# A change to a kernel

A Trainium2 kernel in raw Bass. Each change is traced through the code before it is run; then its result is given, and at the end why.

## The inputs

The reference program's inputs, by name, type and shape:

~~~text
x: float32 [2500, 256]
src: int32 [40000]
dst: int32 [40000]
edge_weight: float32 [40000]
L0_gnn_W0: float32 [256, 256]
L0_gnn_al0: float32 [8, 32]
L0_gnn_ar0: float32 [8, 32]
L0_gnn_b0: float32 [256]
L0_gnn_W1: float32 [256, 256]
L0_gnn_al1: float32 [8, 32]
L0_gnn_ar1: float32 [8, 32]
L0_gnn_b1: float32 [256]
L2_gnn_wn0: float32 [256, 512]
L2_gnn_wr0: float32 [256, 512]
L2_gnn_b0: float32 [512]
L2_gnn_wn1: float32 [512, 256]
L2_gnn_wr1: float32 [512, 256]
L2_gnn_b1: float32 [256]
L2_gnn_wn2: float32 [256, 128]
L2_gnn_wr2: float32 [256, 128]
L2_gnn_b2: float32 [128]
L2_gnn_dw0: float32 [128, 256]
L2_gnn_db0: float32 [256]
L2_gnn_dw1: float32 [256, 512]
L2_gnn_db1: float32 [512]
L2_gnn_dw2: float32 [512, 256]
L2_gnn_db2: float32 [256]
L3_gnn_W: float32 [4, 256, 64]
L3_gnn_a: float32 [4, 1, 128]
~~~

## The kernel

This version passes the check below. Parts that the changes do not touch are left out, as marked.

~~~python
import concourse.bass as bass
from concourse import mybir
from contextlib import ExitStack
P = 128
N = 2500
E = 40000
D = 256
NT = (N + P - 1) // P
NP = NT * P
LAST = N - (NT - 1) * P
NCH = (E + P - 1) // P
NG = (NCH + P - 1) // P
CENTRE = NP // 2
FAR = 1.0e6
BIG = float(2 ** 60)
# ... lines 16 to 22 stand in the diff
    def __init__(self, eng, sem):
        self.eng, self.sem, self.base, self.n = eng, sem, 0, 0
    def __call__(self, ins):
        ins.then_inc(self.sem, 1)
        self.n += 1
        return ins
    def wait(self):
        self.eng.wait_ge(self.sem, self.base + self.n)
    def begin(self, i, per):
        self.start, self.per = self.base + self.n, per
        self.base, self.n = self.start + i * per, 0
    def end(self, trips):
        assert self.n == self.per, (self.n, self.per)
        self.base, self.n = self.start + trips * self.per, 0
def build(nc, x, src, dst, ew, gat0, gat1, sage, dec, gat3, out):
    f32, f16, bf16, i32 = mybir.dt.float32, mybir.dt.float16, mybir.dt.bfloat16, mybir.dt.int32
    ALU, ACT, AX = mybir.AluOpType, mybir.ActivationFunctionType, mybir.AxisListType
    ds = bass.ds
    top = ExitStack()
    with top:
        def sb(name, shape, dt, ctx=top):
            return ctx.enter_context(nc.sbuf_tensor(name, shape, dt))
        names = [0]
        used = []
        class Phase(ExitStack):
            def sb(self, name, shape, dt):
                names[0] += 1
                return self.enter_context(nc.sbuf_tensor(f"{name}_{names[0]}", shape, dt))
# ... lines 51 to 53 left out
            def sem(self, name):
                names[0] += 1
                handle = nc.alloc_semaphore(f"{name}_{names[0]}")
                self.callback(lambda: used.append(handle))
                return handle
# ... lines 59 to 65 left out
        C = sb("C", [P, NT * NP], f16)
        HB = sb("HB", [P, NT * 264], f32)
        R = sb("R", [P, NT * 528], f32)
        Rh = R[:, :].bitcast(f16)
        ident = sb("ident", [P, P], f32)
        ident16 = sb("ident16", [P, P], f16)
# ... lines 72 to 74 left out
        XB = R[:, 0:NT * D]
# ... lines 76 to 78 left out
        wd = nc.dram_tensor("wd", [D * D, 1], f32, kind="Internal").ap()
        xd = nc.dram_tensor("xd", [P, NT * D], f32, kind="Internal").ap()
        rowd = nc.dram_tensor("rowd", [8, NP], f32, kind="Internal").ap()
# ... lines 82 to 92 left out
        def hold(eng, sem, value):
            eng.wait_ge(sem, value)
            eng.sem_inc(dum, 1)
        def chunk(value, most):
            return nc.s_assert_within(value, 0, most, skip_runtime_bounds_check_because=
                                      "a range of chunks starts below NCH and is at most NCH or four chunks long")
        def rows_in(eng, dest, dram, sem):
            eng.dma_start(dest[:, 0:(NT - 1) * D].rearrange("p (t f) -> p t f", f=D),
                          dram[0:(NT - 1) * P, :].rearrange("(t p) f -> p t f", p=P)).then_inc(sem, 16)
            eng.dma_start(dest[0:LAST, (NT - 1) * D:NT * D], dram[(NT - 1) * P:N, :]).then_inc(sem, 16)
        with Phase() as ph:
            raw = [ph.sb(f"raw{i}", [P, NG * P], dt) for i, dt in enumerate((i32, i32, f32))]
# ... lines 105 to 119 left out
            s_xz, s_set, s_in, s_rf, s_t, s_ev, s_lohi, s_all, s_iota, s_z, s_st, s_v = (
                ph.sem(n) for n in ("xz", "set", "in", "rf", "t", "ev", "lohi", "all", "iota", "z", "st", "v"))
# ... lines 122 to 148 left out
            def _(sp):
                sp.wait_ge(s_set, 4)
                full = NCH - 1 - (NG - 1) * P
                for q, a in enumerate((src, dst, ew)):
# ... lines 153 to 157 left out
                    sp.dma_start(raw[q][full:full + 1, (NG - 1) * P:(NG - 1) * P + E - (NCH - 1) * P],
                                 a[(NCH - 1) * P:E].rearrange("(c j) -> c j", c=1)).then_inc(s_in, 16)
                sp.dma_start(wd.rearrange("(p c) a -> p (c a)", p=P), zero[:, :]).then_inc(s_st, 16)
# ... lines 161 to 175 left out
            def _(v):
                ch = Chain(v, s_v)
# ... lines 178 to 240 left out
                ch(v.tensor_tensor(fours, lh[:, 1, :], first, ALU.subtract))
# ... lines 242 to 258 left out
                ch(v.tensor_tensor(table[:, 2 * NT:3 * NT], acc, row[:, 4, :], ALU.subtract))
# ... lines 260 to 264 left out
                ch(v.tensor_tensor(row[:, 5, 2:3], whi, wlo, ALU.subtract))
# ... lines 266 to 271 left out
        with Phase() as ph:
            node16 = ph.sb("node16", [P, NP], f16)
            ohs = ph.sb("ohs", [P, 4, NP], f16)
            ohd = ph.sb("ohd", [P, 4, P], f16)
# ... lines 276 to 280 left out
            s_c, s_oh, s_used, s_out, s_same, s_late, s_abs, s_kdone = (
                ph.sem(n) for n in ("c", "oh", "used", "out", "same", "late", "abs", "kd"))
            s_key = [ph.sem(f"key{w}") for w in range(2)]
            s_x = ph.sem("x")
# ... lines 285 to 288 left out
            bank = lambda b, side: acc[:, b + NB * (side == 1 and b in OWN), :]
            DR = (NCH + 4 * NT - 1) // (4 * NT)
            @block.gpsimd
            def _(g):
                g.iota(node16[:, :], pattern=[[1, NP]], base=-CENTRE, channel_multiplier=0,
# ... lines 294 to 299 left out
                with g.Fori(0, NT * DR // 2) as j:
                    for w in range(2):
# ... lines 302 to 304 left out
                        g.tensor_tensor(same[:, w, :, :], keyr[:, w, :, :],
                                        keyT[:, ds(i * 4, 4)].unsqueeze(2).to_broadcast([P, 4, P]),
                                        ALU.subtract).then_inc(s_same, 1)
# ... lines 308 to 321 left out
            def _(a):
                a.sem_inc(s_late, 8)
                a.sem_inc(s_kdone, 2)
                with a.Fori(0, NT // 2) as half:
                    for side in range(2):
                        t = half * 2 + side
                        fours = a.value_load(table[0:1, ds(t + NT, 1)], min_val=2, max_val=NCH)
                        before = a.value_load(table[0:1, ds(t + 2 * NT, 1)], min_val=0, max_val=NT * NCH)
                        for r in range(DR):
# ... lines 331 to 336 left out
                            for u in range(4):
                                a.activation(same[:, r % 2, u, :], junk[:, u, :], ACT.Relu, bias=1.0, scale=-1.0,
                                             accum_out=late[:, ds(n * 4 + u, 1)]).then_inc(s_late, 1)
                        hold(a, s_used, (before + fours) * 4 + 4)
                        for b in SHARED + OWN:
                            dest = C[:, :].rearrange("p (s d) -> p s d", d=NP)[:, b * PERBANK:(b + 1) * PERBANK, ds(t * P, P)]
                            a.activation(dest, bank(b, side).rearrange("p (s d) -> p s d", d=P), ACT.Copy).then_inc(s_out, 1)
# ... lines 344 to 359 left out
            def _(pe):
                pe.sem_inc(s_used, 4)
                pe.sem_inc(s_out, NB + 1)
                with pe.Fori(0, NT // 2) as half:
                    for side in range(2):
                        t = half * 2 + side
                        fours = pe.value_load(table[0:1, ds(t + NT, 1)], min_val=2, max_val=NCH)
                        before = pe.value_load(table[0:1, ds(t + 2 * NT, 1)], min_val=0, max_val=NT * NCH)
                        def four(i, opening):
                            for u in range(4):
                                pe.wait_ge(s_oh, (before + i) * 8 + u * 2 + 2)
                                for s in range(NT):
                                    b, q = divmod(s, PERBANK)
                                    first_ = opening and u == 0 and q == 0
                                    if first_ and b in [OWN[0]] + SHARED:
                                        pe.wait_ge(s_out, t * NB + 1 + (b in SHARED and 1 + SHARED.index(b)))
                                    m = pe.matmul(bank(b, side)[:, q * P:(q + 1) * P], ohs[:, u, s * P:(s + 1) * P],
                                                  ohd[:, u, :], start=first_, stop=True, skip_group_check=True)
# ... lines 378 to 381 left out
        with Phase() as ph:
            s_w = ph.sem("w")
# ... lines 384 to 388 left out
        X2 = R[:, NT * D:2 * NT * D]
        def skewed(eng, first, step, last):
            first(0, 0)
            with eng.Fori(0, (NT - 2) // 6) as i:
# ... lines 393 to 398 left out
        def norm_memory(ph):
            return {**{n: ph.sb(n, [P, w * NT], f32) for n, w in (("st", 6), ("mv", 2), ("sd", 1), ("nmr", 1))},
                    **{n: ph.sem(n) for n in ("s_add", "s_bn", "s_mv", "s_sd", "s_rs")}}
# ... lines 402 to 428 left out
        def attention(gat, nh, dh, split, norm, sgn, AB, scatter):
            K = D // P
            W2 = D + 2 * nh
            ABv = AB[:, 0:NT * 2 * nh].rearrange("p (t c) -> p t c", c=2 * nh)
            with Phase() as ph:
# ... lines 434 to 438 left out
                rT = ph.sb("rT", [nh, NP], f32)
# ... lines 440 to 442 left out
                psR = [ph.ps(f"psR{u}", [nh, P]) for u in range(2)]
                s_w, s_wx, s_xn, s_T, s_xT, s_M, s_out, s_v, s_rd = (
                    ph.sem(n) for n in ("w", "wx", "xn", "T", "xT", "M", "out", "v", "rd"))
                block = ph.enter_context(nc.Block())
                @block.sync
                def _(sp):
                    if split:
                        for h in range(nh):
# ... lines 451 to 461 left out
                    sp.dma_start(rowd[0:nh, :], rT[:, :]).then_inc(s_rd, 16)
                    sp.wait_ge(s_rd, 16)
                @block.vector
                def _(v):
                    ch = Chain(v, s_v)
                    v.wait_ge(s_w, 16 * (3 * nh if split else 3))
# ... lines 468 to 471 left out
                    for k in range(K):
                        for j in range(2):
                            last = v.tensor_reduce(Wx[:, k, D + j * nh:D + (j + 1) * nh],
# ... lines 475 to 481 left out
                    def turned(t, u):
                        hold(v, s_T, t + 3)
                        hold(v, s_M, t + 1)
                        v.tensor_copy(xT[:, u, :], psT[u][:, :]).then_inc(s_xT, 1)
                    def result(t, u):
                        hold(v, s_M, t + 3)
                        v.tensor_copy(AB[:, ds(t * 2 * nh, 2 * nh)], psH[u][:, D:W2]).then_inc(s_out, 1)
# ... lines 489 to 492 left out
                    def step(t, before, u):
                        turned(t, u)
                        result(before, 1 - u)
                    skewed(v, turned, step, result)
                @block.scalar
                def _(a):
                    if norm:
                        norm_scalar(a, m_)
                    with a.Fori(0, NT // 2) as i:
                        for u in range(2):
                            t = i * 2 + u
                            hold(a, s_T, t + 1)
                            if norm:
                                a.activation(xn[:, u, :], XB[:, ds(t * D, D)], ACT.Relu, bias=m_["nmr"][:, ds(t, 1)],
                                             scale=m_["sd"][:, ds(t, 1)]).then_inc(s_xn, 1)
                            else:
                                a.activation(xn[:, u, :], HB[:, ds(t * D, D)], ACT.Copy).then_inc(s_xn, 1)
                @block.tensor
                def _(pe):
                    pe.sem_inc(s_T, 2)
                    pe.sem_inc(s_M, 2)
# ... lines 514 to 518 left out
                            m = pe.transpose(psT[u][:, k * P:(k + 1) * P], xn[:, u, k * P:(k + 1) * P], ident[:, :])
                        m.then_inc(s_T, 1)
                    def product(t, u):
                        hold(pe, s_xT, t + 3)
                        hold(pe, s_out, t * 4 + 4)
                        for k in range(K):
                            pe.matmul(psH[u][:, :], xT[:, u, k * P:(k + 1) * P], Wx[:, k, :], start=k == 0, stop=k == K - 1)
                        for k in range(K):
                            m = pe.matmul(psR[u][:, :], Wx[:, k, D + nh:W2], xT[:, u, k * P:(k + 1) * P],
                                          start=k == 0, stop=k == K - 1)
                        m.then_inc(s_M, 1)
                    def step(t, before, u):
                        turn(t, u)
                        product(before, 1 - u)
                    skewed(pe, turn, step, product)
            cw = dh + 1
            S2 = nh * 2 * cw
            UV = Rh[:, 0:NT * 2 * S2].rearrange("p (t l c) -> p t l c", l=2, c=S2)
            VP = HB[:, :].bitcast(f16)[:, 0:NT * S2].rearrange("p (t l c) -> p t l c", l=2, c=S2 // 2)
            TH = NT * nh
            heads = Phase()
            with heads as hp:
# ... lines 541 to 546 stand in the diff
                    tt2 = ph.sb("tt2", [P, TH], f32)
                    top1, most = ph.sb("top1", [P, nh + 1], f32), ph.sb("most", [P, nh + 1], f32)
                    kap = ph.sb("kap", [P, 1], f32)
                    F = ph.sb("F", [P, 2, S2], f32)
                    s_vp, s_v, s_top, s_all, s_e, s_ex, s_fac, s_F, s_FV, s_hi, s_lo = (
                        ph.sem(n) for n in ("vp", "v", "top", "all", "e", "ex", "fac", "F", "FV", "hi", "lo"))
                    block = ph.enter_context(nc.Block())
                    th = lambda q: q[:, :].rearrange("p (t h) -> p t h", h=nh)
                    cv, rv = ABv[:, :, 0:nh], ABv[:, :, nh:2 * nh]
                    def side(eng, t, u, w, q, s_done):
                        Fv = F[:, u, :].rearrange("p (h w c) -> p h w c", w=2, c=cw)
                        Ht = HB[:, ds(t * D, D)].rearrange("p (h d) -> p h d", d=dh)
                        qt = q[:, ds(t * nh, nh)].unsqueeze(2)
                        hold(eng, s_lo, t + 1)
                        eng.tensor_tensor(Fv[:, :, w, 0:dh], Ht, qt.to_broadcast([P, nh, dh]), ALU.mult).then_inc(s_done, 1)
                        eng.tensor_copy(Fv[:, :, w, dh:cw], qt).then_inc(s_done, 1)
                    @block.gpsimd
                    def _(g):
                        g.wait_ge(s_top, 1)
                        g.partition_all_reduce(most[:, :], top1[:, :], P, bass.bass_isa.ReduceOp.max).then_inc(s_all, 1)
                        g.wait_ge(s_fac, 1)
                        with g.Fori(0, NT // 2) as i:
                            for u in range(2):
                                side(g, i * 2 + u, u, 1, V, s_FV)
                    @block.vector
                    def _(v):
                        ch = Chain(v, s_v)
                        ch(v.tensor_scalar(th(XC), cv, float(sgn), None, ALU.mult))
                        ch(v.tensor_scalar(th(cB), cv, BIG, None, ALU.mult))
                        if not split:
                            ch(v.tensor_scalar(th(cN), cv, -BIG, None, ALU.mult))
                        ch(v.tensor_reduce(top1[:, nh:nh + 1], hmax[:, :], AX.X, ALU.max))
                        ch.wait()
                        ch(v.tensor_scalar(XC[:, TH - nh:TH], XC[:, TH - nh:TH], padneg[:, 0:1], None, ALU.add))
                        ch.wait()
                        ch(v.tensor_reduce(top1[:, 0:nh], XC[:, :].rearrange("p (t h) -> p h t", h=nh), AX.X, ALU.max))
                        ch.wait()
                        v.sem_inc(s_top, 1)
                        v.wait_ge(s_all, 1)
                        A = most[:, 0:nh].unsqueeze(1).to_broadcast([P, NT, nh])
                        ch(v.tensor_tensor(th(XC), th(XC), A, ALU.subtract))
                        ch(v.tensor_tensor(th(tt), rv, A, ALU.add if sgn > 0 else ALU.subtract))
                        ch(v.tensor_scalar(kap[:, :], most[:, nh:nh + 1], 1.0, None, ALU.max))
                        ch.wait()
                        if sgn > 0:
                            ch(v.tensor_scalar(tt2[:, :], tt[:, :], -(1 - SLOPE), 0.0, ALU.mult, ALU.min))
                            ch.wait()
                            ch(v.tensor_scalar(tt[:, :], tt[:, :], 1 - SLOPE, 0.0, ALU.mult, ALU.min))
                        else:
                            ch(v.tensor_scalar(tt2[:, :], tt[:, :], 1 - SLOPE, 0.0, ALU.mult, ALU.max))
                            ch.wait()
                            ch(v.tensor_scalar(tt[:, :], tt[:, :], -(1 - SLOPE), 0.0, ALU.mult, ALU.max))
                            ch.wait()
                            ch(v.tensor_scalar(tt2[:, :], tt2[:, :], 80.0, None, ALU.min))
                            ch(v.tensor_scalar(tt[:, :], tt[:, :], 80.0, None, ALU.min))
                        ch(v.reciprocal(kap[:, :], kap[:, :]))
                        ch.wait()
                        v.tensor_scalar(kap[:, :], kap[:, :], TOP * LO, None, ALU.mult).then_inc(s_e, 1)
                        v.wait_ge(s_ex, 4)
# ... lines 606 to 611 stand in the diff
                            hold(v, s_hi, t + 1)
                            v.scalar_tensor_tensor(UV[:, ds(t, 1), 1, :], UV[:, ds(t, 1), 0, :], -LO,
                                                   F[:, u, :].unsqueeze(1), ALU.mult, ALU.add).then_inc(s_lo, 1)
                        def step(t, before, u):
                            side(v, t, u, 0, U, s_F)
                            low(before, 1 - u)
                        skewed(v, lambda t, u: side(v, t, u, 0, U, s_F), step, low)
                    @block.scalar
                    def _(a):
                        a.wait_ge(s_e, 1)
                        a.activation(U[:, :], XC[:, :], ACT.Exp).then_inc(s_ex, 1)
                        a.activation(V[:, :], XC[:, :], ACT.Exp, scale=SLOPE).then_inc(s_ex, 1)
                        a.activation(F1[:, :], tt[:, :], ACT.Exp).then_inc(s_ex, 1)
                        a.activation(F2[:, :], tt2[:, :], ACT.Exp).then_inc(s_ex, 1)
                        def high(t, u):
                            hold(a, s_F, t * 2 + 2)
                            hold(a, s_FV, t * 2 + 2)
                            a.activation(UV[:, ds(t, 1), 0, :], F[:, u, :].unsqueeze(1), ACT.Copy,
                                         scale=1 / LO).then_inc(s_hi, 1)
                        def plain(t, u):
                            if not split:
                                hold(a, s_lo, t + 3)
                                uv = Rh[:, ds(t * 2 * S2, 2 * S2)].rearrange("p (l h w c) -> p l h w c", l=2, w=2, c=cw)
                                vp = HB[:, :].bitcast(f16)[:, ds(t * S2, S2)].rearrange("p (l h c) -> p l h c", l=2, c=cw)
                                a.activation(vp, uv[:, :, :, 1], ACT.Copy, scale=-1.0).then_inc(s_vp, 1)
                        def step(t, before, u):
# ... lines 638 to 643 stand in the diff
                RG = 10
                NB = (RG + 2) // 3
                SG = 4
                on_act = [[s for s in range(NT) if split or s % SG < SG - 1 or (p, s) in MORE_ON_ACT] for p in range(PARTS)]
                compared = lambda h, p, s: (h * sum(map(len, on_act)) + sum(map(len, on_act[:p])) +
                                            sum(q < s for q in on_act[p]))
                assert RG == TP * (2 if split else 1)
                with Phase() as ph:
                    rows = ph.sb("rows", [P, 2, W], f32)
                    Rm = ph.sb("Rm", [P, SG, W], bf16)
                    M = ph.sb("M", [P, SG, W], f16)
                    Mn = ph.sb("Mn", [P, SG, W], f16) if split else None
                    tl = ph.sb("tl", [P, RG, cw if split else 2 * cw], f32)
                    stash = None if split else ph.sb("stash", [P, TP, dh], f32)
                    q1 = ph.sb("q1", [P, TP, cw], f32)
                    rec = ph.sb("rec", [P, TP], f32)
                    if scatter:
                        wi, wv = ([ph.sb(f"{n}{w}", [P, 1], dt) for w in range(2)] for n, dt in (("wi", i32), ("wv", f32)))
# ... lines 662 to 669 stand in the diff
                    def banks(b, l):
# ... lines 671 to 681 stand in the diff
                        hold(eng, s_row[p % 2], (h * (PARTS // 2) + p // 2 + 1) * 16)
                    def parts_in_order(eng, steps, rest):
                        def body(h, opening):
                            for p in range(PARTS):
                                landed(eng, h, p)
                                steps(h, p, 0, SG)
                                before = (h, p - 1) if p else None if opening else (h - 1, PARTS - 1)
                                rest(h, p, before)
                        body(0, True)
                        return body
                    @block.scalar
                    def _(a):
# ... lines 694 to 701 stand in the diff
                            q = h * PARTS + p
                            hold(a, s_P, (q + 1) * NT + SG)
                            hold(a, s_E, q + 2)
                            for r, n, part in banks(p % 2, 1):
                                ins = a.activation(tl[:, r:r + n, :], part, ACT.Copy, scale=1 / LO)
                            ins.then_inc(s_tl, 1)
                        def rest(h, p, before):
                            if before:
                                evacuate(*before)
                            steps(h, p, SG, NT)
                        body = parts_in_order(a, steps, rest)
                        with a.Fori(1, nh) as h:
                            body(h, False)
# ... lines 715 to 728 stand in the diff
                                g, u = (h * PARTS + p) * NT + s, s % SG
                                Cs = C[:, s * NP + p * W:s * NP + (p + 1) * W]
# ... lines 731 to 747 stand in the diff
                            factor = lambda Fq: Fq[:, :].rearrange("p (t h) -> p t h", h=nh)[
                                :, p * TP:(p + 1) * TP, ds(h, 1)].to_broadcast([P, TP, cw])
                            xu, xv = (tl[:, 0:TP, :], tl[:, TP:2 * TP, :]) if split else (tl[:, :, 0:cw], tl[:, :, cw:2 * cw])
                            room = HB[:, 0:NT * nh * cw] if split else R[:, :]
                            room = room.rearrange("p (t c) -> p t c", t=NT)
                            held = not split and p == 0
                            o = stash[:, :, :] if held else room[:, p * TP:(p + 1) * TP, ds(h * cw, dh)]
                            def add():
                                hold(v, s_tl, q + 1)
                                for r, n, part in banks(p % 2, 0):
                                    ch(v.tensor_tensor(tl[:, r:r + n, :], part, tl[:, r:r + n, :], ALU.add))
                            def scale():
                                ch.wait()
                                ch(v.tensor_tensor(xv, xv, factor(F2), ALU.mult))
                                ch(v.tensor_tensor(q1[:, :, :], xu, factor(F1), ALU.mult))
                            def both():
                                ch.wait()
                                v.tensor_tensor(q1[:, :, :], q1[:, :, :], xv, ALU.add).then_inc(s_E, 1)
                            def weight():
                                hold(v, s_E, q + 3)
                                ch(v.tensor_scalar(rec[:, :], q1[:, :, dh], 1e-30, None, ALU.max))
# ... lines 769 to 771 left out
                            def mean():
                                ch.wait()
                                ch(v.tensor_tensor(o, q1[:, :, 0:dh], rec[:, :].unsqueeze(2).to_broadcast([P, TP, dh]),
                                                   ALU.mult))
                            def unstash():
                                ch.wait()
                                ch(v.tensor_copy(room[:, 0:TP, ds(h * cw, dh)], stash[:, :, :]))
                            stages = [add, scale, both, weight, inverse, mean]
                            return stages, [unstash] if not split and p == 1 else []
                        def rest(h, p, before):
                            stages, last = evacuation(*before) if before else ([], [])
                            steps(h, p, SG, NT, stages + last)
                        body = parts_in_order(v, steps, rest)
                        with v.Fori(1, nh) as h:
                            ch.begin(h - 1, PARTS * (NB + 5) + (0 if split else 1))
                            body(h, False)
                            ch.end(nh - 1)
                        stages, last = evacuation(nh - 1, PARTS - 1)
                        for stage in stages + last:
                            stage()
                    @block.tensor
                    def _(pe):
                        pe.sem_inc(s_P, SG)
                        with pe.Fori(0, nh) as h:
                            for p in range(PARTS):
# ... lines 797 to 810 stand in the diff
                                                          VP[:, s, :, ds(h * cw, cw)], start=False, stop=True,
                                                          skip_group_check=True)
                                    m.then_inc(s_P, 1)
                    if scatter:
                        @block.gpsimd
                        def _(g):
                            lo = g.value_load(table[0:1, 3 * NT:3 * NT + 1], min_val=0, max_val=NCH - 1)
                            n = g.value_load(table[0:1, 3 * NT + 1:3 * NT + 2], min_val=1, max_val=(NCH + 3) // 4)
                            def write(i, w, c, opening):
                                g.tensor_copy(wi[w][:, :], widx[:, ds(c, 1)]).then_inc(s_wc, 1)
                                g.tensor_copy(wv[w][:, :], ewT[:, ds(c, 1)]).then_inc(s_wc, 1)
                                if not opening:
                                    hold(g, s_wd, i * 16)
                                hold(g, s_wc, i * 2 + 2)
                                g.indirect_dma_start(out=wd[:, :], out_offset=bass.IndirectOffsetOnAxis(ap=wi[w][:, :], axis=0),
                                                     in_=wv[w][:, :], in_offset=None, bounds_check=D * D - 1,
                                                     oob_is_err=False).then_inc(s_wd, 16)
                            write(0, 0, lo, True)
                            write(1, 1, chunk(lo + 1, NG * P - 1), False)
                            with g.Fori(1, n * 2) as i:
                                for w in range(2):
                                    write(i * 2 + w, w, chunk(lo + i * 2 + w, NG * P - 1), False)
                            hold(g, s_wd, n * 64)
        def elu(source, dest, bias_dram, nh, twice, around=None, residual=None):
            cw = D // nh + 1
# ... lines 836 to 838 left out
            with Phase() as ph:
                bias = ph.sb("bias", [P, D], f32)
                e = ph.sb("e", [P, 2, BW], f32)
                s_b, s_v, s_in, s_e, s_ee, s_o = (ph.sem(n) for n in ("b", "v", "in", "e", "ee", "o"))
# ... lines 843 to 850 left out
                if around:
                    around(ph, block, s_in, lambda i: (s_o, order.index((i, rounds - 1)) + 1))
                @block.vector
                def _(v):
                    if bias_dram is not None:
                        v.wait_ge(s_b, 16)
                    def take(n):
                        i, w = order[n]
                        if w == 0:
                            yh = y(i).rearrange("p (t h c) -> p t h c", c=cw - 1, h=nh)
                            room = source.rearrange("p (t c) -> p t c", t=NT)[:, i * TB:(i + 1) * TB, 0:nh * cw]
                            src_ = room.rearrange("p t (h c) -> p t h c", c=cw)[:, :, :, 0:cw - 1]
                            for j in range(TB):
                                if bias_dram is not None:
                                    v.tensor_tensor(yh[:, j], src_[:, j], bias[:, :].rearrange("p (h c) -> p h c", c=cw - 1),
# ... lines 866 to 869 left out
                        else:
                            v.wait_ge(s_o, order.index((i, 0)) + 1)
# ... lines 872 to 874 left out
                    def finish(n):
# ... lines 876 to 878 left out
                        if more:
                            v.wait_ge(residual[1], 16)
                            v.scalar_tensor_tensor(y(i), y(i), 0.0, residual[0][:, i * BW:(i + 1) * BW], ALU.max,
                                                   ALU.add).then_inc(s_v, 1)
                        else:
                            v.tensor_scalar(y(i), y(i), 0.0, -1.0, ALU.max, ALU.add).then_inc(s_v, 1)
                        v.wait_ge(s_ee, n + 1)
                        v.wait_ge(s_v, n + 1)
# ... lines 887 to 903 left out
        def load_residual(ph, block, read, done):
            s_z, s_in = ph.sem("z"), ph.sem("rows")
# ... lines 906 to 913 left out
        elu(R[:, :], HB, gat0[3], 8, False)
        attention(gat1[0:3], 8, 32, False, False, 1, AB, False)
        elu(R[:, :], HB, gat1[3], 8, False, load_residual)
        late_.close()
        K = D // P
        with Phase() as ph:
# ... lines 920 to 924 left out
            s_w, s_xn, s_T, s_xT, s_M, s_out = (ph.sem(n) for n in ("w", "xn", "T", "xT", "M", "out"))
            block = ph.enter_context(nc.Block())
            @block.sync
            def _(sp):
                sp.dma_start(Wl[:, :, :], wd.rearrange("(k p c) a -> p k (c a)", p=P, c=D)).then_inc(s_w, 16)
            @block.vector
            def _(v):
# ... lines 932 to 934 left out
                def turned(t, u):
                    hold(v, s_T, t + 3)
                    hold(v, s_M, t + 1)
                    v.tensor_copy(xT[:, u, :], psT[u][:, :]).then_inc(s_xT, 1)
                def result(t, u):
                    hold(v, s_M, t + 3)
                    v.tensor_tensor(XB[:, ds(t * D, D)], XB[:, ds(t * D, D)], psH[u][:, :], ALU.add).then_inc(s_out, 1)
                def step(t, before, u):
                    turned(t, u)
                    result(before, 1 - u)
                skewed(v, turned, step, result)
            @block.scalar
            def _(a):
                norm_scalar(a, m_)
                with a.Fori(0, NT // 2) as i:
                    for u in range(2):
                        t = i * 2 + u
                        hold(a, s_T, t + 1)
                        a.activation(xn[:, u, :], XB[:, ds(t * D, D)], ACT.Relu, bias=m_["nmr"][:, ds(t, 1)],
                                     scale=m_["sd"][:, ds(t, 1)]).then_inc(s_xn, 1)
            @block.tensor
            def _(pe):
                pe.sem_inc(s_T, 2)
                pe.sem_inc(s_M, 2)
# ... lines 959 to 965 left out
                def product(t, u):
# ... lines 967 to 970 left out
                    m.then_inc(s_M, 1)
# ... lines 972 to 978 left out
        SP = R[:, NT * D:2 * NT * D].bitcast(f16)
        sg = Phase()
        sg.__enter__()
        scale_ = sg.sb("scale", [P, 1], f32)
        rdk = sg.sb("rdk", [P, NT], f32)
        def parts(w, source, scaled):
            SPv = SP[:, 0:NT * 2 * w].rearrange("p (t l c) -> p t l c", l=2, c=w)
            with Phase() as ph:
                PU = 4
                L = ph.sb("L", [P, PU, w], f32)
                lsc = ph.sb("lsc", [P, 1], f32)
                mx, mxa = ph.sb("mx", [P, 1], f32), ph.sb("mxa", [P, 1], f32)
                s_v, s_m, s_a, s_s, s_h, s_L, s_lo = (ph.sem(n) for n in ("v", "m", "a", "s", "h", "L", "lo"))
# ... lines 992 to 998 left out
                def _(v):
                    ch = Chain(v, s_v)
# ... lines 1001 to 1015 left out
                    v.sem_inc(s_lo, 1)
                    with v.Fori(0, NT // PU) as i:
                        for u in range(PU):
                            t = i * PU + u
                            hold(v, s_lo, i * PU + 1)
                            v.tensor_scalar(L[:, u, :], source[:, ds(t * w, w)], lsc[:, 0:1], None, ALU.mult).then_inc(s_L, 1)
                        hold(v, s_L, i * PU + PU)
                        for u in range(PU):
                            t = i * PU + u
                            hold(v, s_h, t + 1)
                            v.scalar_tensor_tensor(SPv[:, ds(t, 1), 1, :], SPv[:, ds(t, 1), 0, :], -LO,
                                                   L[:, u, :].unsqueeze(1), ALU.mult, ALU.add).then_inc(s_lo, 1)
                @block.scalar
                def _(a):
                    a.wait_ge(s_s, 1)
                    with a.Fori(0, NT // PU) as i:
                        for u in range(PU):
                            t = i * PU + u
                            a.activation(SPv[:, ds(t, 1), 0, :], source[:, ds(t * w, w)].unsqueeze(1), ACT.Copy,
                                         scale=scale_[:, 0:1]).then_inc(s_h, 1)
            return SPv
        def neighbours(pe, psA, SPv, t, s0, s1, psD=None, ones=None):
            for s in range(s0, s1):
                lhsT = C[:, ds(t * P + s * NP, P)]
# ... lines 1040 to 1043 left out
        with Phase() as ph:
            m_ = norm_memory(ph)
            s_x, s_n = ph.sem("x"), ph.sem("n")
# ... lines 1047 to 1055 left out
            def _(a):
                norm_scalar(a, m_)
                for t in range(NT):
                    a.activation(HB[:, t * D:(t + 1) * D], XB[:, t * D:(t + 1) * D], ACT.Relu, bias=m_["nmr"][:, t:t + 1],
                                 scale=m_["sd"][:, t:t + 1]).then_inc(s_n, 1)
# ... lines 1061 to 1063 left out
        with Phase() as ph:
# ... lines 1065 to 1068 left out
            ones = ph.sb("ones", [P, 1], f16)
            tl = ph.sb("tl", [P, 2, D], f32)
# ... lines 1071 to 1078 left out
            s_c, s_w, s_A, s_tl, s_own, s_mean, s_T, s_xT, s_1, s_hT, s_O, s_out, s_v = (
                ph.sem(n) for n in ("c", "w", "A", "tl", "own", "mean", "T", "xT", "1", "hT", "O", "out", "v"))
# ... lines 1081 to 1085 left out
            def _(sp):
                for j, w in enumerate((wn0, wr0)):
                    sp.dma_start(W0[:, j * K:(j + 1) * K, :], w.rearrange("(k p) f -> p k f", p=P)).then_inc(s_w, 16)
                for j, w in enumerate((wn1, wr1)):
# ... lines 1090 to 1094 left out
            def _(pe):
# ... lines 1096 to 1098 left out
                def total(t, u, s0=0, s1=NT):
                    if s0 == 0:
                        hold(pe, s_mean, t + 1)
                    m = neighbours(pe, psA[u], SPv, t, s0, s1, psD[u][:, :], ones[:, :])
                    if s1 == NT:
# ... lines 1104 to 1141 left out
            def _(a):
                a.sem_inc(s_T, 2)
                a.sem_inc(s_O, 2)
                def own(t, u):
                    hold(a, s_T, t + 1)
                    a.activation(xs[:, u, D:2 * D], HB[:, ds(t * D, D)], ACT.Copy).then_inc(s_own, 1)
                def low(t, u):
                    hold(a, s_mean, t + 1)
                    hold(a, s_A, t + 1)
                    a.activation(tl[:, u, :], psA[u][:, D:2 * D], ACT.Copy, scale=1 / LO).then_inc(s_tl, 1)
                def copies(t, u):
                    hold(a, s_T, t + 3)
                    a.activation(xT[:, u, :], psT[:, :], ACT.Copy).then_inc(s_xT, 1)
# ... lines 1155 to 1169 left out
            def _(v):
                v.sem_inc(s_mean, 2)
                v.sem_inc(s_out, 2)
                def mean(t, u):
                    hold(v, s_tl, t + 1)
                    hold(v, s_xT, t + 1)
                    v.tensor_scalar(rdeg[:, ds(t, 1)], psD[u][:, :], 1.0, None, ALU.max).then_inc(s_v, 1)
                    v.tensor_tensor(xs[:, u, 0:D], psA[u][:, 0:D], tl[:, u, :], ALU.add).then_inc(s_v, 1)
                    hold(v, s_v, t * 4 + 2)
                    v.reciprocal(rdeg[:, ds(t, 1)], rdeg[:, ds(t, 1)]).then_inc(s_v, 1)
                    hold(v, s_v, t * 4 + 3)
                    v.tensor_scalar(xs[:, u, 0:D], xs[:, u, 0:D], rdeg[:, ds(t, 1)], 16 / TOP, ALU.mult, ALU.mult).then_inc(s_mean, 1)
                    v.sem_inc(s_v, 1)
# ... lines 1183 to 1195 left out
        with Phase() as ph:
            W2 = ph.sb("W2", [P, K, 2 * H2], f32)
            b2r = ph.sb("b2r", [P, H2], f32)
            tl = ph.sb("tl", [P, 2, D], f32)
# ... lines 1200 to 1204 left out
            s_w, s_A, s_tl, s_x, s_T, s_xT, s_O, s_out, s_v = (
                ph.sem(n) for n in ("w", "A", "tl", "x", "T", "xT", "O", "out", "v"))
            block = ph.enter_context(nc.Block())
            @block.sync
            def _(sp):
                for j, w in enumerate((wn2, wr2)):
# ... lines 1211 to 1213 left out
            def _(pe):
                pe.sem_inc(s_xT, 2)
                def total(t, u, s0=0, s1=NT):
                    if s0 == 0:
                        hold(pe, s_x, t + 1)
                    m = neighbours(pe, psA[u], SPv, t, s0, s1)
                    if s1 == NT:
# ... lines 1221 to 1246 left out
            def _(a):
                a.sem_inc(s_O, 2)
                def low(t, u):
                    hold(a, s_x, t + 1)
                    hold(a, s_A, t + 1)
                    a.activation(tl[:, u, :], psA[u][:, D:2 * D], ACT.Copy, scale=1 / LO).then_inc(s_tl, 1)
                def copy(t, u):
                    hold(a, s_T, t + 1)
                    hold(a, s_O, t + 1)
                    a.activation(xT[:, u, :], psT[u][:, :], ACT.Copy).then_inc(s_xT, 1)
# ... lines 1257 to 1261 left out
            def _(v):
                v.sem_inc(s_x, 2)
                v.sem_inc(s_out, 4)
                def layer(t, u):
                    hold(v, s_tl, t + 1)
                    hold(v, s_xT, t + 1)
                    v.tensor_tensor(xs[:, u, :], psA[u][:, 0:D], tl[:, u, :], ALU.add).then_inc(s_v, 1)
                    hold(v, s_v, t * 2 + 1)
                    v.scalar_tensor_tensor(xs[:, u, :], xs[:, u, :], rdk[:, ds(t, 1)], HB[:, ds(t * D, D)],
                                           ALU.mult, ALU.add).then_inc(s_v, 1)
                    hold(v, s_v, t * 2 + 2)
# ... lines 1273 to 1286 left out
        with Phase() as ph:
# ... lines 1288 to 1292 left out
            tl = ph.sb("tl", [P, 2, H2], f32)
# ... lines 1294 to 1304 left out
            s_w, s_A, s_tl, s_x, s_T, s_xT, s_0, s_h0, s_1, s_h1, s_O, s_out, s_v, s_y = (
                ph.sem(n) for n in ("w", "A", "tl", "x", "T", "xT", "0", "h0", "1", "h1", "O", "out", "v", "y"))
            s_xr = [ph.sem(f"xr{u}") for u in range(2)]
# ... lines 1308 to 1322 left out
            def three_deep(eng, step):
                step(0, 0, 0, layers=False, last=False)
                step(1, 0, 1, last=False)
                with eng.Fori(0, (NT // 2 - 1) // 3) as j:
# ... lines 1327 to 1332 left out
            def _(pe):
# ... lines 1334 to 1336 left out
                def total(t, u, s0=0, s1=NT):
                    if s0 == 0:
                        hold(pe, s_x, t + 1)
                    m = neighbours(pe, psA[u], SPv, t, s0, s1)
                    if s1 == NT:
# ... lines 1342 to 1383 left out
            def _(a):
# ... lines 1385 to 1387 left out
                def low(t, u):
                    hold(a, s_x, t + 1)
                    hold(a, s_A, t + 1)
                    a.activation(tl[:, u, :], psA[u][:, H2:2 * H2], ACT.Copy, scale=1 / LO).then_inc(s_tl, 1)
                def copy(t, u):
                    hold(a, s_T, t + 1)
                    hold(a, s_0, t + 1)
                    a.activation(xT[:, u, :], psT[:, :], ACT.Copy).then_inc(s_xT, 1)
# ... lines 1396 to 1419 left out
            def _(v):
                v.sem_inc(s_x, 2)
                v.sem_inc(s_out, 2)
                def layer(t, u):
                    hold(v, s_tl, t + 1)
                    hold(v, s_xT, t + 1)
                    v.tensor_tensor(xs[:, u, :], psA[u][:, 0:H2], tl[:, u, :], ALU.add).then_inc(s_v, 1)
                    hold(v, s_v, t * 2 + 1)
                    v.scalar_tensor_tensor(xs[:, u, :], xs[:, u, :], rdk[:, ds(t, 1)], HB[:, ds(t * D, H2)],
                                           ALU.mult, ALU.add).then_inc(s_v, 1)
                    hold(v, s_v, t * 2 + 2)
# ... lines 1431 to 1447 left out
        with Phase() as ph:
            G4 = 4
            psU = [ph.ps(f"psU{u}", [P, G4 * P], f16) for u in range(4)]
            psL = [ph.ps(f"psL{u}", [P, G4 * P], f16) for u in range(4)]
            s_t, s_u, s_l, s_m, s_st = (ph.sem(n) for n in ("t", "u", "l", "m", "st"))
            block = ph.enter_context(nc.Block())
            Cv = C[:, :].rearrange("p (s d) -> p s d", d=NP)
            groups = [(i, j, min(j + G4, NT)) for i in range(NT) for j in range(i, NT, G4)]
            @block.tensor
            def _(pe):
                for n, (i, j0, j1) in enumerate(groups):
# ... lines 1459 to 1467 left out
            def _(v):
                for n, (i, j0, j1) in enumerate(groups):
# ... lines 1470 to 1472 left out
            def _(a):
                for n, (i, j0, j1) in enumerate(groups):
                    a.wait_ge(s_t, n + 1)
                    k = 1 if j0 == i else 0
                    if j1 - j0 > k:
                        a.activation(Cv[:, j0 + k:j1, i * P:(i + 1) * P],
                                     psU[n % 4][:, k * P:(j1 - j0) * P].rearrange("p (s d) -> p s d", d=P),
                                     ACT.Copy).then_inc(s_u, 1)
# ... lines 1481 to 1490 left out
        with Phase() as last:
            xr = last.sb("xr", [P, NT * D], f32)
            s_xr, s_res = last.sem("xr"), last.sem("res")
# ... lines 1494 to 1524 left out
~~~

## The check

Each version is built for the chip and then run in the instruction-level simulator with its race detector on. The run must end, and the outputs must be finite and agree with the reference within bounds. A version can fail by a data race, a semaphore race, a deadlock, NaN or inf, wrong values, a read of memory that it has not written, or a refusal by the build. The simulator fills memory that was never written with NaN and refuses most reads of bytes that still belong to an earlier tile. The race detector takes semaphore waits and drains, with what follows from them, as order. Queue order serves between TensorE's matmuls and transposes, except in the row-tile case below; on another engine it does not order a compute instruction's write after an earlier compute instruction's read, whatever the distance. It also counts as data races, when nothing orders them, two engines on one PSUM bank and 32-partition quadrant, reads included; two matmuls from different row tiles of one tiling mode into one bank and quadrant; and two Pool instructions in which different Q7 cores both read or both write the same 16 partitions, the cores being counted from each operand's start partition. A wait on an engine's compute instruction covers its earlier compute instructions. Most reads of SBUF or PSUM bytes last written under another tensor's name are refused, padding included.

## Change 1, to the kernel above

~~~diff
--- before.py
+++ after.py
@@ -16,7 +16,7 @@
 LO = 2048.0
 TOP = 32768.0
 SLOPE = 0.2
-MORE_ON_ACT = {(1, 11)}
+MORE_ON_ACT = {(0, 7), (1, 11)}
 EPS = 1e-5
 OOB = 1 << 20
 class Chain:
@@ -541,6 +541,8 @@
                 cB = hp.sb("cB", [P, TH], f32)
                 cN = None if split else hp.sb("cN", [P, TH], f32)
                 F1, F2 = hp.sb("F1", [P, TH], f32), hp.sb("F2", [P, TH], f32)
+                TURNED = [t for t in range(NT) if not split or t % 5 in (1, 3)]
+                VS = hp.sb("VS", [P, len(TURNED), 2, S2 // 2], f16) if split else None
                 with Phase() as ph:
                     U, V = ph.sb("U", [P, TH], f32), ph.sb("V", [P, TH], f32)
                     XC, tt = ph.sb("XC", [P, TH], f32), ph.sb("tt", [P, TH], f32)
@@ -606,6 +608,10 @@
                         ch(v.tensor_scalar(U[:, :], U[:, :], kap[:, 0:1], None, ALU.mult))
                         ch(v.tensor_scalar(V[:, :], V[:, :], kap[:, 0:1], 1.0 if split else -1.0, ALU.mult, ALU.mult))
                         ch.wait()
+                        if split:
+                            turned = V[:, :].rearrange("p (a b h) -> p a b h", b=5, h=nh)[:, :, 1:4:2, :]
+                            ch(v.tensor_scalar(turned, turned, -1.0, None, ALU.mult))
+                            ch.wait()
                         v.sem_inc(s_lo, 2)
                         v.sem_inc(s_fac, 1)
                         def low(t, u):
@@ -638,6 +644,12 @@
                             high(t, u)
                             plain(before, 1 - u)
                         skewed(a, high, step, plain)
+                        if split:
+                            a.wait_ge(s_lo, NT + 2)
+                            uv = UV.rearrange("p t l (h w c) -> p t l h w c", w=2, c=cw)
+                            for n, t in enumerate(TURNED):
+                                a.activation(VS[:, n].rearrange("p l (h c) -> p l h c", c=cw), uv[:, t, :, :, 1], ACT.Copy,
+                                             scale=-1.0).then_inc(s_vp, 1)
                 PARTS = 4 if split else 2
                 TP = NT // PARTS
                 W = TP * P
@@ -662,8 +674,8 @@
                     XW = cw if split else 2 * cw
                     ps = [[ph.ps(f"ps{b}{j}", [P, 3 * 2 * XW]) for j in range(NB)] for b in range(2)]
                     s_row = [ph.sem(f"row{b}") for b in range(2)]
-                    s_R, s_M, s_cut, s_P, s_E, s_tl, s_v, s_wc, s_wd = (
-                        ph.sem(n) for n in ("R", "M", "cut", "P", "E", "tl", "v", "wc", "wd"))
+                    s_R, s_M, s_Mn, s_cut, s_P, s_E, s_tl, s_v, s_wc, s_wd = (
+                        ph.sem(n) for n in ("R", "M", "Mn", "cut", "P", "E", "tl", "v", "wc", "wd"))
                     block = ph.enter_context(nc.Block())
                     def region(b, r, l0=0, l1=2):
                         return ps[b][r // 3][:, (r % 3) * 2 * XW + l0 * XW:(r % 3) * 2 * XW + l1 * XW]
@@ -671,11 +683,20 @@
                         for j in range(NB):
                             n = min(3, RG - 3 * j)
                             yield 3 * j, n, ps[b][j][:, 0:n * 2 * XW].rearrange("p (r l c) -> p r l c", l=2, c=XW)[:, :, l, :]
+                    ONE = TURNED
+                    TWO = [s for s in range(NT) if s not in ONE]
+                    def cut(eng, q, s, wait):
+                        if s < 0:
+                            q, s = q - 1, s + NT
+                        steps, sem = (ONE, s_M) if s in ONE else (TWO, s_Mn)
+                        wait(eng, sem, (q + 2) * len(steps) + steps.index(s) + 1)
                     @block.sync
                     def _(sp):
                         with sp.Fori(0, nh) as h:
                             for p in range(PARTS):
-                                sp.wait_ge(s_M, (h * PARTS + p) * NT + NT)
+                                if TWO:
+                                    hold(sp, s_Mn, (h * PARTS + p + 1) * len(TWO))
+                                sp.wait_ge(s_M, (h * PARTS + p + 1) * len(ONE))
                                 sp.dma_start(rows[:, p % 2, :], rowd[ds(h, 1), p * W:(p + 1) * W].to_broadcast([P, W])
                                              ).then_inc(s_row[p % 2], 16)
                     def landed(eng, h, p):
@@ -694,8 +715,7 @@
                         def steps(h, p, s0, s1):
                             for s in range(s0, s1):
                                 if s in on_act[p]:
-                                    g = (h * PARTS + p) * NT + s
-                                    hold(a, s_M, g + 1 + 2 * NT - SG)
+                                    cut(a, h * PARTS + p, s - SG, hold)
                                     a.activation(Rm[:, s % SG, :], rows[:, p % 2, :], ACT.Relu,
                                                  bias=cB[:, ds(h + s * nh, 1)]).then_inc(s_R, 1)
                         def evacuate(h, p):
@@ -715,14 +735,16 @@
                         evacuate(nh - 1, PARTS - 1)
                     @block.vector
                     def _(v):
-                        v.sem_inc(s_M, 2 * NT)
+                        v.sem_inc(s_M, 2 * len(ONE))
+                        if TWO:
+                            v.sem_inc(s_Mn, 2 * len(TWO))
                         v.sem_inc(s_E, 2)
                         ch = Chain(v, s_v)
-                        def low_part(g, s, p):
+                        def low_part(h, p, s):
                             u = s % SG
-                            v.wait_ge(s_cut, g + 1)
+                            v.wait_ge(s_cut, (h * PARTS + p) * len(TWO) + TWO.index(s) + 1)
                             Cs = C[:, s * NP + p * W:s * NP + (p + 1) * W]
-                            v.tensor_tensor(Mn[:, u, :], Cs, M[:, u, :], ALU.subtract).then_inc(s_M, 1)
+                            v.tensor_tensor(Mn[:, u, :], Cs, M[:, u, :], ALU.subtract).then_inc(s_Mn, 1)
                         def steps(h, p, s0, s1, between=()):
                             between = list(between)
                             for s in range(s0, s1):
@@ -731,17 +753,17 @@
                                 if s in on_act[p]:
                                     v.wait_ge(s_R, compared(h, p, s) + 1)
                                     v.wait_ge(s_P, g + 1)
-                                    v.tensor_tensor(M[:, u, :], Rm[:, u, :], Cs, ALU.min).then_inc(s_cut if split else s_M, 1)
+                                    v.tensor_tensor(M[:, u, :], Rm[:, u, :], Cs, ALU.min).then_inc(s_M if s in ONE else s_cut, 1)
                                 else:
                                     v.wait_ge(s_P, g + 1)
                                     v.scalar_tensor_tensor(M[:, u, :], rows[:, p % 2, :], cN[:, ds(h + s * nh, 1)], Cs,
                                                            ALU.is_gt, ALU.mult).then_inc(s_M, 1)
-                                if split and s:
-                                    low_part(g - 1, s - 1, p)
+                                if s - 1 in TWO:
+                                    low_part(h, p, s - 1)
                                 if between:
                                     between.pop(0)()
-                            if split and s1 == NT:
-                                low_part(g, s, p)
+                            if s1 == NT and s in TWO:
+                                low_part(h, p, s)
                             assert not between
                         def evacuation(h, p):
                             q = h * PARTS + p
@@ -797,14 +819,18 @@
                                 q = h * PARTS + p
                                 hold(pe, s_E, q + 1)
                                 for s in range(NT):
-                                    pe.wait_ge(s_M, q * NT + s + 1 + 2 * NT)
+                                    cut(pe, q, s, lambda eng, sem, value: eng.wait_ge(sem, value))
                                     for r in range(RG):
                                         first = s == 0 and r % 3 == 0
                                         side = r // TP if split else 0
-                                        lhsT = (M, Mn)[side][:, s % SG, (r % TP) * P:(r % TP + 1) * P]
+                                        lhsT = (Mn if side and s in TWO else M)[:, s % SG, (r % TP) * P:(r % TP + 1) * P]
                                         rhs = UV[:, s, :, ds(h * (2 * cw) + side * cw, XW)]
                                         m = pe.matmul(region(p % 2, r), lhsT, rhs, start=first, stop=True,
                                                       skip_group_check=True)
+                                        if split and side and s in TURNED:
+                                            m = pe.matmul(region(p % 2, r), C[:, s * NP + p * W + (r % TP) * P:][:, 0:P],
+                                                          VS[:, TURNED.index(s), :, ds(h * cw, cw)], start=False, stop=True,
+                                                          skip_group_check=True)
                                         if not split:
                                             both = region(p % 2, r).rearrange("p (l c) -> p l c", l=2)
                                             m = pe.matmul(both[:, :, cw:2 * cw], C[:, s * NP + p * W + r * P:][:, 0:P],
~~~

### Trace

1. The hunks, in order.
 - `MORE_ON_ACT` gains `(0, 7)`, which affects the `Rm`, `s_R` and `compared` paths of the unsplit form.
 - `TURNED` and a new `VS` [P, len(TURNED), 2, S2 // 2] f16 are added in `heads`.
 - A negation of some columns of `V` is added on the vector queue.
 - ScalarE copies fill `VS` after `skewed`, incrementing `s_vp`.
 - A new semaphore `s_Mn` is added.
 - `ONE`, `TWO` and `cut` are added, and sync waits on two semaphores.
 - ScalarE's wait for `Rm` goes through `cut`.
 - Vector seeds `s_M` and `s_Mn`. `low_part` is keyed by (h, p, s) and runs only for `TWO`.
 - PE waits through `cut`, picks `M` or `Mn`, and adds a `C` by `VS` matmul.

2. Sizes. NT = 20, NP = 2560. Split: PARTS = 4, TP = 5, W = 640, RG = 10. `TURNED` = 1, 3, 6, 8, 11, 13, 16, 18, which is 8 entries. `TWO` = 0, 2, 4, 5, 7, 9, 10, 12, 14, 15, 17, 19, which is 12. Unsplit: `ONE` is all 20 and `TWO` is empty.

3. Unsplit, s = 7, p = 0. `on_act[0]` grows from 15 to 16 entries, and `compared` sums real lengths, so vector's `s_R` target moves with ScalarE's increments. Slot 3 of `Rm` is now also written at s = 7. The cut wait for s = 3 has value (q+2)*20+4, and the old formula gives g+1+40-4 = 20q+44, which is the same. For s = 0 the new value is (q+1)*20+17 and the old is 20q+37, again equal. The write at s = 7 comes after `evacuate`, like those of 4 to 6. No new cycle appears.

4. Unsplit vector. `s_M if s in ONE` is always `s_M`. `s - 1 in TWO` and `s in TWO` are false, so `Mn` (None) is never touched. PE waits (q+2)*20+s+1, as before. `side` is 0, so the lhsT is `M`. Sync waits (q+1)*20, as before.

5. Split seeds. `s_M` starts at 16 and `s_Mn` at 24. ScalarE at q = 0: s = 0 looks at 16 (ONE, index 6), value 15; s = 1 at 17 (index 10), 23; s = 2 at 18, 16; s = 3 at 19, 24. All are met by the seeds. At s = 4 it waits for `Mn` of 0: 24+1 = 25. That increment comes from `low_part(h, p, 0)`, issued after the `M` write of s = 1, which needs only `Rm` of 1, already issued. No cycle. The last trip, s = 19, waits for 15 (index 9): (q+2)*12+10, produced at vector step 16.

6. Does `s_cut` match? It is incremented only for `TWO`. `low_part` waits (h*4+p)*12+index+1: 1 for s = 0 and 12 for s = 19. At q = 1, s = 0 it is 13. That also orders the read of `M[u]` behind its write. The call for 19 comes from `s1 == NT and s in TWO`, and no entry is skipped between the ranges, since s = 4 looks at 3, which is in `ONE`.

7. Reuse of `M` and `Mn` slots. Vector's write at s waits `s_P` >= g+1 with seed 4, so PE step g-4 is finished. The vector read in `low_part` of that slot must also be over. PE step g-4 waited for `s_Mn` of it when in `TWO`, so the chain goes through PE and does not rest on queue order. For `ONE` there is no such read. `Mn` of s is written after the `M` of s+1, or of 19 itself, so the same `s_P` wait covers it.

8. PE readiness. For s = 1: `s_M` >= (q+2)*8+1, seed 16 plus 8q plus one. For s = 19: `s_Mn` >= (q+2)*12+12. In the second case `M` is also read for side 0, and `low_part` waited for `s_cut`, so `M` is complete. Each wait counts increments of vector alone.

9. Sync and `rows`. Part q overwrites the slot of part q-2. `s_M` >= (q+1)*8 is 16+(q-1)*8, all `ONE` steps through q-2; `s_Mn` >= (q+1)*12 is the same for `TWO`. The ScalarE reads of `rows` precede the `M` steps through `s_R`. With only one of the two waits step 18 or 19 could be open, but both stand before the DMA.

10. Algebra. Unsplit forms -V in UV and +V in `VP`, giving C*V - M*V. Split used (C-M)*V. For turned t, V is negated, so `M` gives -M*V, and `VS` = -UV gives +V times `C`. The view `(a b h)` with b = 5 and `1:4:2` picks t%5 of 1 and 3, matching `TURNED`. The denominator column comes from the same `qt`, so it turns too. `UV` low and high are negated exactly in f16, so VS loses nothing. Cancellation leaves an fp32 residue, which is assumed here, not shown, to stay small relative to wanted terms.

11. Vector order of the negation. `ch.wait()` stands before it, and a wait follows before `s_fac`, so GpSimd's `side(..., V, s_FV)` reads the turned values. The operand has partition plus dims 4, 2, nh, which is legal in SBUF.

12. `VS` writes. `a.wait_ge(s_lo, NT + 2)` wants 22: seed 2 plus 20 from `low`. Each `low` held for `s_hi`, so ScalarE's own `UV` writes are also complete. The shapes [P, 2, nh, cw] match on both sides. All 8 entries are written under the name `VS`. PE reads them in a later block. The block's closing order is not printed, yet `UV` crosses the same boundary.

13. New matmul. The lhsT `C` slice starts at s*2560+p*640+(r%5)*128, 128 wide, f16, and at most reaches the end of row block s. The rhs is [P, 2, cw], 2*cw columns, as is the region. `start=False` follows the s = 0 start in each bank, since 0 is not turned. The Trainium skill's PSUM page says a matmul without the first flag adds where the bit is set, and the UV matmul just set or kept it. `m` at r = 9 is the new matmul, so `s_P` counts it.

14. Space. `VS` takes 16*S2 bytes, about 8.3 KiB at S2 near 520 to 528. The split phase holds rows, Rm, M and Mn at 5120 each, 20480, while the unsplit one holds rows, Rm and M at 10240 each, 30720. The split phase plus `VS` stays below the unsplit one. Other residents are left out, so the total cannot be formed.

15. Weighing. No fault was found. The riskiest new access is PE's read of `VS` and of bare `M` for turned steps; `cut` with the seed 16 closes that of `M`, while `a.wait_ge(s_lo, NT + 2)` only puts ScalarE's copies into `VS` behind the `UV` writes, and PE's read of `VS` rests on the block boundary of step 12. Remaining doubt lies in unseen space and in the builder's handling of the added pieces. The version is expected to pass.

Verdict before the run: it passes the check (chance of passing: 85 in 100).

### Result

The version passed the check.

## Why change 1 passed

A near version read memory that it had not written, or went out of bounds:

~~~text
RuntimeError: Attempt to read data for sbuf tensor Mn_453 (id: 190) accessed memory that's potentially conflicting with
  - xT_282 (line 50, 
~~~

From that version to this one:

~~~diff
--- before.py
+++ after.py
@@ -824,5 +824,5 @@
                                         first = s == 0 and r % 3 == 0
                                         side = r // TP if split else 0
-                                        lhsT = (M, Mn)[side][:, s % SG, (r % TP) * P:(r % TP + 1) * P]
+                                        lhsT = (Mn if side and s in TWO else M)[:, s % SG, (r % TP) * P:(r % TP + 1) * P]
                                         rhs = UV[:, s, :, ds(h * (2 * cw) + side * cw, XW)]
                                         m = pe.matmul(region(p % 2, r), lhsT, rhs, start=first, stop=True,
~~~

In the split form only the steps in `TWO` get an `Mn`; `low_part` is no longer called for 1, 3, 6, 8, 11, 13, 16 and 18. The easiest break is PE's operand for `side` 1 at those steps. `lhsT = (Mn if side and s in TWO else M)` keeps it right. It gives `M` times the negated V, and the extra matmul of `C` with `VS` adds V times `C`, so the sum is `C - M` times V, the old product.

The near version kept `(M, Mn)[side]`. At s = 1 it reads `Mn` slot 1, whose first writer is `low_part` for s = 5, while `cut` makes PE wait there on `s_M` only. The message names a read of `Mn_453` that meets bytes of `xT_282`. That fits an unwritten slot; the message is cut before any instruction, so s = 1 as the exact step is likely. The deciding rule is the check's refusal of bytes last written under another tensor's name. That `VS` lies over turned steps only follows from the code: both the `1:4:2` view and `TURNED` pick t % 5 of 1 and 3.

On a chip. No chip run of this version is shown, and a pass in the simulator leaves that open.

The trace in hindsight. The forecast was right. Steps 8, 10 and 13 carry it: the waits, the sign algebra and the extra matmul. No step says that `Mn` slot 1 stays unwritten until s = 5 and slot 3 until s = 7; step 15 only names "bare `M` for turned steps". Step 9 is false in part: "With only one of the two waits step 18 or 19 could be open". With `s_M` alone step 19 is open; with `s_Mn` alone nothing is, since its last increment comes after the `M` writes of both. Step 14's "about 8.3 KiB" is 8320 to 8448 bytes, 8.1 to 8.25 KiB. Step 12 rested on the unprinted block end, and step 10's size bound was asserted. The pass settles space, the block boundary and the values for the check.

To carry over. When a change stops producing a buffer for some loop steps, list each slot's first writer and check that every consumer's operand choice uses the same step set as the producer and the wait. Where a sign flip replaces the missing operand, check that the flipped columns and the compensating product cover that same set.
